# A change to a kernel

A Trainium2 kernel in raw Bass. Each change is traced through the code before it is run; then its result is given, and at the end why.

## The inputs

The reference program's inputs, by name, type and shape:

~~~text
x: float32 [32, 112, 256]
ctx_768: float32 [32, 375, 192]
L0_xattn_Wq: float32 [256, 512]
L0_xattn_Wk: float32 [192, 512]
L0_xattn_Wv: float32 [192, 512]
L0_xattn_Wout: float32 [512, 256]
L0_xattn_bout: float32 [256]
L0_ffn_Wr: float32 [256, 8]
L0_ffn_rb: float32 [8]
L0_ffn_W1: float32 [8, 256, 512]
L0_ffn_W2: float32 [8, 512, 256]
L0_ffn_W3: float32 [8, 256, 512]
L0_ffn_Ws1: float32 [256, 512]
L0_ffn_Ws2: float32 [512, 256]
L0_ffn_Ws3: float32 [256, 512]
~~~

## The kernel

This version passes the check below. Parts that the changes do not touch are left out, as marked.

~~~python
from contextlib import ExitStack
import concourse.bass as bass
from concourse import mybir
F32 = mybir.dt.float32
F32R = mybir.dt.float32r
U32 = mybir.dt.uint32
ALU = mybir.AluOpType
ACT = mybir.ActivationFunctionType
AX = mybir.AxisListType
EPS = 1e-5
def wait(eng, sem, count):
    if not isinstance(count, int) or count > 0:
        eng.wait_ge(sem, count)
# ... lines 14 to 38 left out
        before = among(PROLOGUE)
    else:
        before = among(PROLOGUE) - ("w" in kinds) + among(names_of(1, False)) * p
# ... lines 42 to 76 left out
def build(nc, x, ctx, Wq, Wk, Wv, Wout, bout, Wr, rb, W1, W2, W3, Ws1, Ws2, Ws3, out):
    B, N, D = x.shape
# ... lines 79 to 83 left out
    E, _, H = W1.shape
    TOKENS = B * N
# ... lines 86 to 88 left out
    PAIRS = B // 2
# ... lines 90 to 93 left out
    TILES = TOKENS // 128
    CHUNK = 512
    CHUNKS = TOKENS // CHUNK
    TC = CHUNK // 128
    MH = H // 128
    PIECES = 6
    DONE_TILES = 2
# ... lines 101 to 110 left out
    sem = lambda name: top.enter_context(nc.semaphore(name))
    with top:
        stage = sb("stage", [128, 4096])
        w_hi1 = sb("w_hi1", [128, PIECES * 512], F32R)
# ... lines 115 to 130 left out
        bank = [banks[i // 2][:, i % 2, :] for i in range(8)]
# ... lines 132 to 148 left out
def attention(nc, g):
    (x, ctx, Wq, Wk, Wv, Wout, bout, Ws1, Ws2, Ws3) = (g[k] for k in "x ctx Wq Wk Wv Wout bout Ws1 Ws2 Ws3".split())
    (N, D, M, ME, INNER, HEADS, DH, KR, KT, CT, PAIRS, N2, QSCALE) = (
        g[k] for k in "N D M ME INNER HEADS DH KR KT CT PAIRS N2 QSCALE".split())
    (stage, w_hi1, w_lo1, ident, bank, banks, weights_in, bout_in, x1, x1_stored, sw_hi, x1_dram, load_expert, shared_piece) = (
        g[k] for k in "stage w_hi1 w_lo1 ident bank banks weights_in bout_in x1 x1_stored sw_hi x1_dram load_expert shared_piece".split())
    (x1_first, xn2, stats2, mean_var2, var_eps2, rstd2, minus_half2, eps2, firstT_hi, firstT_lo, second_bias) = (
        g[k] for k in "x1_first xn2 stats2 mean_var2 var_eps2 rstd2 minus_half2 eps2 firstT_hi firstT_lo second_bias".split())
    (wr, rb_sb, wr_split, first_logits, router_in, W1, W2, W3, Wr, rb, PIECES, TC, CHUNK, E) = (
        g[k] for k in "wr rb_sb wr_split first_logits router_in W1 W2 W3 Wr rb PIECES TC CHUNK E".split())
    (wsplit, half_in, half_hi, half_lo, stage_free, HALVES, sw_ready) = (
        g[k] for k in "wsplit half_in half_hi half_lo stage_free HALVES sw_ready".split())
    outf, z_first, DONE_TILES, H, MH, x1_second, first_rows = (
# ... lines 162 to 165 left out
    sem = lambda name: own.enter_context(nc.semaphore(name))
    with own:
# ... lines 168 to 200 left out
        sil = [stage[:, 3072 + i * 512:3584 + i * 512] for i in range(2)]
        hid = [ctx_in[i][:].rearrange("p t c -> p (t c)")[:, 0:512] for i in range(2)]
        hT_hi, hT_lo = [[w[:, i, :].rearrange("p (m n) -> p m n", m=MH) for i in range(2)] for w in (wk_hi, wk_lo)]
# ... lines 204 to 271 left out
        def _(sp):
# ... lines 273 to 315 left out
            def body(p, two_more=True):
                first = isinstance(p, int) and p == 0
# ... lines 318 to 366 left out
        def _(pool):
# ... lines 368 to 386 left out
            def split_values(name, b, n_hi, n_v, at_v):
# ... lines 388 to 394 left out
                pool.tensor_tensor(v_both[b][:, t, :, 1, :], raw, v_both[b][:, t, :, 0, :].bitcast(F32),
                                   ALU.subtract).then_inc(v_ready, 1)
            def add_bout(i, n):
                pool.wait_ge(res_loaded[i], 16 * n)
                pool.tensor_tensor(x_res[i][:], x_res[i][:], bout_sb[:], ALU.add).then_inc(res_biased, 1)
            def split_piece(h, m):
# ... lines 401 to 403 left out
                pool.tensor_tensor(raw.bitcast(F32R), raw, hi.bitcast(F32), ALU.subtract).then_inc(half_lo, 1)
            def lo_of_weights(p, m):
# ... lines 406 to 408 left out
                for j in (2 * m, 2 * m + 1):
                    cols = slice(j * 512, (j + 1) * 512)
                    pool.wait_ge(sw_hi, j + 1)
                    pool.tensor_tensor(w_lo1[:, cols], shared_piece(j), w_hi1[:, cols].bitcast(F32),
                                       ALU.subtract).then_inc(sw_ready, 1)
# ... lines 414 to 422 left out
            def normalise(p, s):
                two = slice(2 * (s % 2), 2 * (s % 2) + 2)
                pool.wait_ge(inv_ready, 8 * p + s + 1)
                pool.tensor_tensor(probs[:, two, :], probs[:, two, :],
                                   inv_sum[:, 2 * s:2 * s + 2].rearrange("p (e o) -> p e o", o=1).to_broadcast([N, 2, M]),
                                   ALU.mult).then_inc(probs_ready, 1)
            def first_rstd_of():
                pool.wait_ge(norm_consts2, 2)
                pool.wait_ge(first_var, 1)
                pool.tensor_tensor(var_eps2[:], mean_var2[:, :, 1], eps2[:], ALU.add).then_inc(first_var_eps, 1)
                pool.wait_ge(first_var_eps, 1)
                pool.tensor_tensor(rstd2[:], var_eps2[:], minus_half2[:], ALU.pow).then_inc(first_rstd, 1)
            def second_rstd_of():
                pool.wait_ge(second_var, 1)
                pool.tensor_tensor(var_eps2[:], mean_var2[:, :, 1], eps2[:], ALU.add).then_inc(second_var_eps, 1)
# ... lines 438 to 443 left out
            def body(p):
                first = isinstance(p, int) and p == 0
# ... lines 446 to 492 left out
            pool.tensor_tensor(second_bias[:], mean_var2[:, :, 0], rstd2[:], ALU.mult).then_inc(second_product, 1)
            pool.wait_ge(second_product, 1)
            pool.tensor_scalar(second_bias[:], second_bias[:], -1.0, None, ALU.mult).then_inc(second_bias_ready, 1)
            pool.wait_ge(second_bias_ready, 1)
        @block.scalar
        def _(act):
# ... lines 499 to 505 left out
            def unit(n_made, name, b, ps, n_v=None, at_v=None):
                act.wait_ge(unit_made, n_made)
                if name[0] == "x":
                    act.activation(xT_hi[:], ps[:, 0:2 * N2].rearrange("p (k n) -> p k n", k=2),
                                   ACT.Copy).then_inc(unit_hi, 1)
                elif name[0] == "t":
                    act.activation(firstT_hi[:, int(name[1]), :], ps[:], ACT.Copy).then_inc(unit_hi, 1)
                elif name[0] == "q":
                    act.activation(q_hi[:, heads_of(name), :, :], ps_q(ps), ACT.Copy).then_inc(unit_hi, 1)
                elif name[0] == "k":
                    act.activation(k_hi[b][:, int(name[1]), :], ps[:, 0:ME], ACT.Copy).then_inc(unit_hi, 1)
                elif name[0] == "v":
                    wait(act, v_ready, n_v - 2)
                    act.activation(v_raw[at_v][:], ps[0:KR, :], ACT.Copy).then_inc(unit_hi, 1)
# ... lines 520 to 526 left out
            def ctx_hi(i, n, p=None):
# ... lines 528 to 530 left out
                act.activation(cT_hi[i][:], ctx_in[i][:], ACT.Copy).then_inc(ctx_hi_ready[i], 1)
# ... lines 532 to 543 left out
            def copy_cross(p, s):
                act.wait_ge(o_made, 8 * p + s + 1)
                act.activation(o_cross[:], o_parts(O_BANK)[64:128, :, 0, :], ACT.Copy).then_inc(cross_ready, 1)
            def high_of_sums(p, s):
                act.wait_ge(sum_ready, 8 * p + s + 1)
                act.activation(oT_hi[s // 4][:, s % 4, :], o_sum, ACT.Copy).then_inc(o_hi_ready, 1)
            def hi_of_piece(h, m):
                act.wait_ge(half_in, 48 * (h + 1))
                act.activation(stage[:, m * 512:(m + 1) * 512].bitcast(F32R), stage[:, 1536 + m * 512:2048 + m * 512],
                               ACT.Copy).then_inc(half_hi, 1)
            def hi_of_weights(p, m):
# ... lines 555 to 558 left out
                for j in (2 * m, 2 * m + 1):
                    act.activation(w_hi1[:, j * 512:(j + 1) * 512], shared_piece(j), ACT.Copy).then_inc(sw_hi, 1)
            def shared_unit(p, name):
# ... lines 562 to 564 left out
                if name[0] == "g":
                    act.activation(sil[t % 2], ps[:], ACT.Silu).then_inc(unit_hi, 1)
                else:
                    act.activation(hT_hi[t % 2], ps.rearrange("p (m n) -> p m n", m=MH), ACT.Copy).then_inc(unit_hi, 1)
# ... lines 569 to 576 left out
            def high_of_probs(p, s):
                act.wait_ge(pT_made, 8 * p + s + 1)
                wait(act, o_made, 8 * p + s - 1)
                act.activation(pT_hi[:, s % 2, :, :, :],
                               PT_BANKS[0:KR, :, 0:KT * N].rearrange("p e (t n) -> p t e n", t=KT),
                               ACT.Copy).then_inc(pT_hi_ready, 1)
            def exponential(p, s, e):
                h = 2 * s + e
                act.wait_ge(max_ready, 8 * p + s + 1)
                wait(act, pT_made, 8 * p + s - 1)
                act.activation(probs[:, h % 4, :], S_BANKS[0:N, e, 0:M], ACT.Exp, bias=neg_max[:, h:h + 1],
                               accum_out=row_sum[:, h:h + 1]).then_inc(exp_ready, 1)
            def body(p):
                first = isinstance(p, int) and p == 0
# ... lines 591 to 658 left out
                if isinstance(p, int) and p == 0:
                    act.wait_ge(router_in, 32)
                    act.activation(wr_split[:, :, 0:E], wr[:], ACT.Copy).then_inc(wr_hi_ready, 1)
# ... lines 662 to 731 left out
        def _(dve):
            def statistics(n):
                wait(dve, rstd_ready, n - 1)
# ... lines 735 to 750 left out
            def unit(n_hi, name, b, ps):
                dve.wait_ge(unit_hi, n_hi)
                if name[0] == "x":
                    dve.tensor_tensor(xT_lo[:], ps[:, 0:2 * N2].rearrange("p (k n) -> p k n", k=2),
                                      xT_hi[:].bitcast(F32), ALU.subtract).then_inc(unit_done, 1)
                elif name[0] == "t":
                    dve.tensor_tensor(firstT_lo[:, int(name[1]), :], ps[:], firstT_hi[:, int(name[1]), :].bitcast(F32),
                                      ALU.subtract).then_inc(unit_done, 1)
                elif name[0] == "q":
                    heads = heads_of(name)
                    dve.tensor_tensor(q_lo[:, heads, :, :], ps_q(ps), q_hi[:, heads, :, :].bitcast(F32),
                                      ALU.subtract).then_inc(unit_done, 1)
                elif name[0] == "k":
                    m = int(name[1])
                    dve.tensor_tensor(k_lo[b][:, m, :], ps[:, 0:ME], k_hi[b][:, m, :].bitcast(F32),
                                      ALU.subtract).then_inc(unit_done, 1)
            def residual(count, i, n_res, n_store, ps):
                dve.wait_ge(unit_made, count)
                dve.wait_ge(res_biased, n_res)
                wait(dve, x1_stored[i], 16 * (n_store + i))
                dve.tensor_tensor(x1[i][:], ps[0:N, 0:D], x_res[i][:], ALU.add).then_inc(unit_done, 1)
            def ctx_lo(i, n):
                dve.wait_ge(ctx_hi_ready[i], n)
                dve.tensor_tensor(cT_lo[i][:], ctx_in[i][:], cT_hi[i][:].bitcast(F32),
                                  ALU.subtract).then_inc(ctx_lo_ready[i], 1)
# ... lines 776 to 789 left out
            def shared_unit(p, name, ps):
                t = int(name[1])
                if name[0] == "u":
                    dve.wait_ge(unit_made, unit_count(p, True, name))
                    dve.wait_ge(unit_hi, split_count(p, True, f"g{t}"))
                    dve.tensor_tensor(hid[t % 2], ps[:], sil[t % 2], ALU.mult).then_inc(unit_done, 1)
                elif name[0] == "h":
                    dve.wait_ge(unit_hi, split_count(p, True, name))
                    dve.tensor_tensor(hT_lo[t % 2], ps.rearrange("p (m n) -> p m n", m=MH), hT_hi[t % 2].bitcast(F32),
                                      ALU.subtract).then_inc(unit_done, 1)
                else:
                    dve.wait_ge(unit_made, unit_count(p, True, name))
                    dve.tensor_tensor(x1_first[:, t, :], x1_first[:, t, :], ps[:, 0:D], ALU.add).then_inc(unit_done, 1)
# ... lines 803 to 823 left out
            def low_of_probs(p, s):
                dve.wait_ge(pT_hi_ready, 8 * p + s + 1)
                dve.tensor_tensor(pT_lo[:, s % 2, :, :, :],
                                  PT_BANKS[0:KR, :, 0:KT * N].rearrange("p e (t n) -> p t e n", t=KT),
                                  pT_hi[:, s % 2, :, :, :].bitcast(F32), ALU.subtract).then_inc(pT_ready, 1)
# ... lines 829 to 831 left out
            def add_cross(p, s):
                dve.wait_ge(cross_ready, 8 * p + s + 1)
                dve.tensor_tensor(o_most[:], o_parts(O_BANK)[0:DH, :, 1, :], o_cross[:], ALU.add).then_inc(most_ready, 1)
# ... lines 835 to 840 left out
            def low_of_sums(p, s):
                dve.wait_ge(o_hi_ready, 8 * p + s + 1)
                dve.tensor_tensor(oT_lo[s // 4][:, s % 4, :], o_sum, oT_hi[s // 4][:, s % 4, :].bitcast(F32),
                                  ALU.subtract).then_inc(o_ready, 1)
# ... lines 845 to 860 left out
            def low_of_router():
                dve.wait_ge(wr_hi_ready, 1)
                dve.tensor_tensor(wr_split[:, :, E:], wr[:], wr_split[:, :, 0:E].bitcast(F32), ALU.subtract).then_inc(wr_ready, 1)
            def body(p):
                first = isinstance(p, int) and p == 0
# ... lines 866 to 1014 left out
        def _(pe):
# ... lines 1016 to 1023 left out
            def open_unit(name, ps, before):
# ... lines 1025 to 1027 left out
                if name[0] == "k":
                    cols = heads_cols(name)
# ... lines 1030 to 1050 left out
            def unit(name, ps, before):
# ... lines 1052 to 1062 left out
                elif name[0] == "q":
                    for m in range(2):
                        cols = slice((2 * int(name[1]) + m) * 128, (2 * int(name[1]) + m + 1) * 128)
# ... lines 1066 to 1107 left out
            def shared_down(p, t):
# ... lines 1109 to 1113 left out
                cols = [slice(2048 + m * D, 2048 + (m + 1) * D) for m in range(MH)]
# ... lines 1115 to 1156 left out
            def scores(p, last, s):
# ... lines 1158 to 1163 left out
                wait(pe, exp_ready, 16 * p + 2 * s)
# ... lines 1165 to 1170 left out
            def sums(p, s):
# ... lines 1172 to 1175 left out
                wait(pe, o_ready, 8 * p + s)
# ... lines 1177 to 1183 left out
            def turn_probs(p, s):
                pe.wait_ge(probs_ready, 8 * p + s + 1)
                wait(pe, pT_ready, 8 * p + s)
# ... lines 1187 to 1191 left out
            def body(p):
                first = isinstance(p, int) and p == 0
# ... lines 1194 to 1302 left out
def experts(nc, g):
    (outf, x1_dram, wsplit, xs_dram, HALVES, ROW, CAP, TOKENS) = (
        g[k] for k in "outf x1_dram wsplit xs_dram HALVES ROW CAP TOKENS".split())
    PAIRS, wr_split, first_logits, rb_sb, x1_stored, first_x, first_rows, z_first, DONE_TILES, x1_second = (
# ... lines 1307 to 1309 left out
    (D, E, H, TILES, CHUNK, CHUNKS, TC, MH, PIECES, RSCALE) = (
        g[k] for k in "D E H TILES CHUNK CHUNKS TC MH PIECES RSCALE".split())
    (stage, w_hi1, w_lo1, ident, bank) = (g[k] for k in "stage w_hi1 w_lo1 ident bank".split())
    BLOCK = 128
    BLOCKS = (2 * TOKENS - 1) // BLOCK + E
    SHARED_FIRST = TILES - DONE_TILES
    STEPS = [("S", t) for t in range(DONE_TILES, TILES)] + [("R", j) for j in range(BLOCKS)]
    LAST = len(STEPS)
    RANK_STEPS = [3 * c + 1 for c in range(CHUNKS)]
    SLOT = PIECES * 1024
# ... lines 1320 to 1324 left out
    sem = lambda name: own.enter_context(nc.semaphore(name))
    with own:
        ring = sb("ring", [128, 2 * SLOT + TILES * D], F32R)
        acc = ring[:, 2 * SLOT:2 * SLOT + TILES * D].bitcast(F32).rearrange("p (t d) -> p t d", d=D)
# ... lines 1329 to 1333 left out
        hT_hi = [sb(f"hT_hi{i}", [128, MH, BLOCK], F32R) for i in range(2)]
        hT_lo = [sb(f"hT_lo{i}", [128, MH, BLOCK], F32R) for i in range(2)]
# ... lines 1336 to 1341 left out
        FREE = TC * 2 * ROW
        sil = [stage[:, FREE + i * H:FREE + (i + 1) * H] for i in range(2)]
        hid = [sb(f"hid{i}", [128, H]) for i in range(2)]
# ... lines 1345 to 1353 left out
        both = sb("both", [128, TILES, E], F32R)
        both_sum = sb("both_sum", [128, E])
        seen = sb("seen", [128, CHUNKS + 1, E], F32R)
        at = sb("at", [128, TC, E])
# ... lines 1358 to 1363 left out
        dump, earlier = sb("dump", [128, BLOCKS + 1]), sb("earlier", [128, BLOCKS + 1])
# ... lines 1365 to 1384 left out
        A3, A1, HT, YB, XB = bank[0:2], bank[2:4], bank[4], bank[5], bank[6:8]
        x1_loaded = [sem(f"x1_loaded{c}") for c in range(CHUNKS)]
# ... lines 1387 to 1397 left out
        chosen_ready, chosen_exp, shares_ready = sem("chosen_ready"), sem("chosen_exp"), sem("shares_ready")
        z_stored = sem("z_stored")
        a3_made, a1_made, sil_ready, hid_ready = sem("a3_made"), sem("a1_made"), sem("sil_ready"), sem("hid_ready")
        t_made, h_hi_ready, h_ready = sem("t_made"), sem("h_hi_ready"), sem("h_ready")
        y_made, y_added, y_copied = sem("y_made"), sem("y_added"), sem("y_copied")
        xg_in = [sem(f"xg_in{i}") for i in range(4)]
        to_row_ready = sem("to_row_ready")
        xr_made, xr_hi_ready, xr_ready = sem("xr_made"), sem("xr_hi_ready"), sem("xr_ready")
# ... lines 1406 to 1417 stand in the diff
            return sum(kind == "R" for kind, _ in STEPS[:g])
        def step_of(j):
            return SHARED_FIRST + j
        block = own.enter_context(nc.Block())
        @block.sync
        def _(sp):
            x1_rows = x1_dram.rearrange("(t p) d -> p t d", p=128)
            for c in [2, 0, 1] + list(range(3, CHUNKS)):
                if c == CHUNKS - 1:
                    for i in range(2):
                        sp.wait_ge(x1_stored[i], 16 * (PAIRS + i))
                ts = slice(max(c * TC, DONE_TILES), (c + 1) * TC)
                sp.dma_start(acc[:, ts, :], x1_rows[:, ts, :]).then_inc(x1_loaded[c], 16)
            def fill(e):
                for k in range(2):
                    cols = slice((e % 3) * SLOT + k * SLOT // 2, (e % 3) * SLOT + (k + 1) * SLOT // 2)
                    sp.dma_start(ring[:, cols].bitcast(F32).rearrange("p (m n) -> p m n", m=PIECES),
                                 wsplit[2 * e + k].rearrange("m p n -> p m n")).then_inc(ring_in, 16)
            def store_z(c):
                ts = slice(max(c * TC, DONE_TILES), (c + 1) * TC)
                sp.wait_ge(y_added, TC * (c + 1) - DONE_TILES)
                sp.dma_start(z_rows[:, ts, :], acc[:, ts, :]).then_inc(z_stored, 16)
# ... lines 1440 to 1447 left out
            for e in range(E):
                end = sp.value_load(row_end[0:1, e:e + 1], min_val=0, max_val=E * CAP - BLOCK)
                sp.dma_start(xs_dram[bass.ds(end, BLOCK), :], zero_row[:]).then_inc(padded, 16)
# ... lines 1451 to 1453 left out
            for i in range(3):
                sp.wait_ge(scattered[i], 16 * 2 * TC * ((CHUNKS + 2 - i) // 3))
            for j in range(AHEAD):
                row = sp.value_load(from_row[0:1, j:j + 1], min_val=0, max_val=E * CAP - BLOCK)
                sp.dma_start(xg[j][:], xs_dram[bass.ds(row, BLOCK), :]).then_inc(xg_in[j], 16)
            for c in range(5, CHUNKS):
                store_z(c)
            sp.wait_ge(z_stored, 16 * CHUNKS)
            for e in range(2, E):
                sp.wait_ge(ring_in, 32 * e)
                if e > 2:
                    sp.wait_ge(y_made, sp.value_load(ring_free[0:1, e - 2:e - 1], min_val=1, max_val=LAST))
# ... lines 1466 to 1469 left out
        def _(pool):
            def rstd_of(c):
                pool.wait_ge(var_ready, c - 1)
                pool.wait_ge(xn_ready, TC * (c - 1))
                pool.tensor_scalar(var_eps[:], mean_var[:, :, 1], EPS, 1.0, ALU.add, ALU.mult).then_inc(var_eps_ready, 1)
# ... lines 1475 to 1477 left out
                pool.tensor_tensor(nbias[:], mean_var[:, :, 0], rstd[:], ALU.mult).then_inc(nbias_half, 1)
                pool.wait_ge(nbias_half, c - 1)
                pool.tensor_scalar(nbias[:], nbias[:], -1.0, None, ALU.mult).then_inc(rstd_ready, 1)
# ... lines 1481 to 1509 left out
            def scatter_rows(c):
# ... lines 1511 to 1517 left out
                for i in range(2):
                    for t in range(TC):
                        n = i * TC + t
                        if n in SCATTER_STEPS:
                            pool.wait_ge(hid_ready, RANK_STEPS[c] + SCATTER_STEPS[n] + 1)
# ... lines 1523 to 1526 left out
            def scatter_y(j):
# ... lines 1528 to 1535 left out
                if j == 0:
                    pool.wait_ge(z_stored, 16 * CHUNKS)
                pool.wait_ge(y_copied, j + 1)
                pool.indirect_dma_start(
                    out=outf[:, :], out_offset=bass.IndirectOffsetOnAxis(ap=to_row[:, j:j + 1], axis=0),
                    in_=y_sb[j % 4], in_offset=None, bounds_check=TOKENS - 1, oob_is_err=False,
                    compute_op=ALU.add).then_inc(y_out[j % 2], 16)
# ... lines 1543 to 1550 left out
            for c in range(CHUNKS):
                exp_of(c)
                if c + 2 < CHUNKS:
                    rstd_of(c + 2)
                scatter_rows(c)
                if c + 2 < CHUNKS:
                    ids(c + 2)
            pool.wait_ge(plan_ready, 1)
            for j in range(BLOCKS):
                scatter_y(j)
        @block.scalar
        def _(act):
# ... lines 1563 to 1575 stand in the diff
                act.activation(hT_hi[g % 2][:], HT[:].rearrange("p (m n) -> p m n", m=MH), ACT.Copy).then_inc(h_hi_ready, 1)
            def copy_y(g):
                j = STEPS[g][1]
                act.wait_ge(y_made, g + 1)
                wait(act, y_out[j % 2], 16 * (j // 2 - 1))
                act.wait_ge(to_row_ready, j + 1)
                act.activation(y_sb[j % 4], YB[:, 0:D], ACT.Copy, scale=share[:, j:j + 1]).then_inc(y_copied, 1)
            def hi_of_block(j):
                act.wait_ge(xr_made, j + 1)
                if j >= 2:
                    act.wait_ge(a1_made, step_of(j - 2) + 1)
                act.activation(xr_hi[j % 2][:], XB[j % 2][:, 0:2 * BLOCK].rearrange("p (k n) -> p k n", k=2),
                               ACT.Copy).then_inc(xr_hi_ready, 1)
            def gather(j):
                act.wait_ge(xr_made, j - 3)
                act.wait_ge(to_row_ready, j - 3)
                row = act.value_load(from_row[0:1, j:j + 1], min_val=0, max_val=E * CAP - BLOCK)
                act.dma_start(xg[j % 4][:], xs_dram[bass.ds(row, BLOCK), :]).then_inc(xg_in[j % 4], 16)
            def copies_of_first():
                for t in range(TC):
                    src = first_x[:, t, :].rearrange("p (o d) -> p o d", o=1).to_broadcast([128, 2, D])
                    act.activation(rows[0][:, t, :, 0:D], src, ACT.Copy).then_inc(rows_copied, 1)
            def normed(c):
                wait(act, rstd_ready, c - 1)
# ... lines 1600 to 1603 left out
                for t in range(TC):
                    x1_rows = acc[:, c * TC + t, :] if c > 1 else x1_second[:, t, :]
# ... lines 1606 to 1608 left out
            def hi_of_x(c):
                for k in range(2):
                    act.wait_ge(xT_made, 2 * (c - 1) + k + 1)
                    if c >= 2 and k == 0:
                        before = max([b for b in range(c) if XT_BUF[b] == XT_BUF[c]], default=None)
                        if before is not None:
                            act.wait_ge(a1_made, TC * (before + 1) - DONE_TILES)
                    act.activation(xT_hi[c][:, k, :], XB[k][:], ACT.Copy).then_inc(xT_hi_ready, 1)
# ... lines 1617 to 1640 left out
        def _(dve):
            links = [0]
            def statistics(c):
                dve.wait_ge(x1_loaded[c], 16)
# ... lines 1645 to 1648 left out
                wait(dve, rstd_ready, c - 2)
# ... lines 1650 to 1652 left out
            def lo_of_x(c):
                for k in range(2):
                    dve.wait_ge(xT_hi_ready, 2 * (c - 1) + k + 1)
                    dve.tensor_tensor(xT_lo[c][:, k, :], XB[k][:], xT_hi[c][:, k, :].bitcast(F32),
                                      ALU.subtract).then_inc(xT_ready, 1)
# ... lines 1658 to 1661 left out
            def take_picks(c):
                ts = slice(c * TC, (c + 1) * TC)
                wait(dve, logits_made, c)
                src = (XB[0] if c > 0 else first_logits)[:, 0:TC * 2 * E].rearrange("p (t e) -> p t e", e=2 * E)
                linked(dve.tensor_scalar(part[:], src[:, :, E:], RSCALE, None, ALU.mult))
                dve.scalar_tensor_tensor(logits[:, ts, :], src[:, :, 0:E], RSCALE, part[:],
                                         ALU.mult, ALU.add).then_inc(logits_ready, 1)
# ... lines 1669 to 1686 left out
                dve.tensor_tensor(seen[:, c + 1, :], seen[:, c, :].bitcast(F32), both_sum[:],
                                  ALU.add).then_inc(both_ready, 1)
            def take_slots(c):
                ts = slice(c * TC, (c + 1) * TC)
# ... lines 1691 to 1695 left out
                dve.tensor_tensor(rows[c % 3][:, :, :, D + 1].rearrange("p t i -> p i t"), chosen_e[:],
                                  total_inv[:].rearrange("p (o t) -> p o t", o=1).to_broadcast([128, 2, TC]),
                                  ALU.mult).then_inc(shares_ready, 1)
                dve.wait_ge(ranks_made, c + 1)
                dve.tensor_tensor(at[:], XB[1][:, 0:TC * E].rearrange("p (t e) -> p t e", t=TC),
                                  base_e[:].rearrange("p (o e) -> p o e", o=1).to_broadcast([128, TC, E]),
                                  ALU.add).then_inc(ranks_read, 1)
# ... lines 1703 to 1707 left out
                dve.tensor_copy(slot_u[:, :, ts], slot_f[:]).then_inc(slots_ready, 1)
            def plan_experts():
# ... lines 1710 to 1712 left out
                dve.tensor_tensor(row_end[:], count[:], base_e[:], ALU.add).then_inc(ends_ready, 1)
# ... lines 1714 to 1732 left out
            def plan_sums():
                dve.tensor_reduce(expert1[:], past[:], AX.X, ALU.add)
                for n in range(3):
                    last = dve.tensor_reduce(of_block[:, n, :], past_of[:, n], AX.X, ALU.add)
                linked(last)
            def plan_rows():
                dve.tensor_scalar(last_row[:], blocks_f[:, E - 1:E], float(BLOCK), float((E - 1) * CAP - BLOCK),
                                  ALU.mult, ALU.add)
                dve.tensor_scalar(ring_at[:], of_block[:, 0, :], float(SLOT), None, ALU.mult)
                dve.tensor_scalar(ring_need[:], expert1[:], 32.0, None, ALU.mult)
                dve.tensor_scalar(ring_free[:], blocks_up[:], float(SHARED_FIRST), None, ALU.add)
                dve.tensor_tensor(within[:], iota_j[:], of_block[:, 1, :], ALU.subtract)
                linked(dve.tensor_scalar(first_row[:], expert1[:], float(CAP), -float(CAP), ALU.mult, ALU.add))
                dve.scalar_tensor_tensor(row_f[:], within[:], float(BLOCK), first_row[:], ALU.mult, ALU.add)
                linked(dve.scalar_tensor_tensor(left[:], within[:], -float(BLOCK), of_block[:, 2, :], ALU.mult, ALU.add))
                dve.tensor_scalar(from_row[:], row_f[:], last_row[:, 0:1], None, ALU.min)
                linked(dve.scalar_tensor_tensor(must_f[:, 1:BLOCKS], within[:, 1:BLOCKS], 0.0, earlier[:, 0:BLOCKS - 1],
                                                ALU.is_le, ALU.add))
                dve.tensor_scalar(must_land[:, 1:BLOCKS], must_f[:, 1:BLOCKS], 16.0, None, ALU.mult)
                dve.scalar_tensor_tensor(outside[:], left[:], iota_p[:, 0:1], dump[:, 0:BLOCKS], ALU.is_le,
                                         ALU.mult).then_inc(plan_ready, 1)
            def take_chosen(c):
                ts = slice(c * TC, (c + 1) * TC)
                linked(dve.tensor_tensor(picked[:], pick[:, :, ts, :],
                                         logits[:, ts, :].rearrange("p (o t) e -> p o t e", o=1).to_broadcast([128, 2, TC, E]),
                                         ALU.mult))
                linked(dve.tensor_reduce(chosen[:], picked[:], AX.X, ALU.add))
                linked(dve.tensor_tensor(most[:], chosen[:, 0, :], chosen[:, 1, :], ALU.max))
                dve.tensor_tensor(chosen[:], chosen[:],
                                  most[:].rearrange("p (o t) -> p o t", o=1).to_broadcast([128, 2, TC]),
                                  ALU.subtract).then_inc(chosen_ready, 1)
            def hidden(g):
                dve.wait_ge(sil_ready, g + 1)
# ... lines 1766 to 1778 stand in the diff
            def lo_of_block(j):
                dve.wait_ge(xr_hi_ready, j + 1)
                dve.tensor_tensor(xr_lo[j % 2][:], XB[j % 2][:, 0:2 * BLOCK].rearrange("p (k n) -> p k n", k=2),
                                  xr_hi[j % 2][:].bitcast(F32), ALU.subtract).then_inc(xr_ready, 1)
            def rows_of_block(j):
# ... lines 1784 to 1804 stand in the diff
                if 0 <= j < BLOCKS:
                    lo_of_block(j)
                    rows_of_block(j)
                if g < SHARED_FIRST:
                    c, at_step = (g + 3) // 3, (g + 1) % 3
                    if at_step == 0:
                        if c < CHUNKS:
                            take_picks(c)
                    elif at_step == 1:
                        if c < CHUNKS:
                            lo_of_x(c)
                        if 0 <= c - 1 < CHUNKS:
                            take_chosen(c - 1)
                    elif c + 1 < CHUNKS:
# ... lines 1819 to 1828 left out
        @block.tensor
        def _(pe):
            ring_off = {}
            def six(o, xs, ws):
                for k in range(2):
                    (hi, lo), (whi, wlo) = xs[k], ws[k]
                    pe.matmul(o, hi, whi, start=(k == 0), stop=False)
                    pe.matmul(o, hi, wlo, start=False, stop=False)
# ... lines 1837 to 1848 stand in the diff
                return last
            def tokens(g):
                n = STEPS[g][1]
                return [(xr_hi[n % 2][:, k, :], xr_lo[n % 2][:, k, :]) for k in range(2)]
            def weights_up(g, first):
                off = ring_off[STEPS[g][1]]
                at = [k * SLOT // 2 + (0 if first else H) for k in range(2)]
                return [(ring[:, bass.ds(off + a, H)], ring[:, bass.ds(off + a + 3 * H, H)]) for a in at]
            def weights_down(g, m):
                off = ring_off[STEPS[g][1]]
                a = (m // 2) * SLOT // 2 + 2 * H + (m % 2) * D
                return ring[:, bass.ds(off + a, D)], ring[:, bass.ds(off + a + 3 * H, D)]
            def up3(g):
                kind, n = STEPS[g]
                if kind == "R":
                    pe.wait_ge(xr_ready, n + 1)
# ... lines 1865 to 1904 stand in the diff
                wait(pe, y_copied, routed_done(g))
                ws = [weights_down(g, m) for m in range(MH)]
                for n in range(2):
                    for m in range(MH):
                        pe.matmul(YB[:, 0:D], hT_hi[g % 2][:, m, :], ws[m][n], start=(m == 0 and n == 0), stop=False)
                pe.wait_ge(h_ready, g + 1)
                for m in range(MH):
                    mm = pe.matmul(YB[:, 0:D], hT_lo[g % 2][:, m, :], ws[m][0], start=False, stop=(m == MH - 1))
                mm.then_inc(y_made, 1)
            def turn_block(j):
                pe.wait_ge(xg_in[j % 4], 16 * (j // 4 + 1))
                wait(pe, xr_ready, j - 1)
                if j < 2:
                    pe.wait_ge(plan_ready, 1)
                for k in range(2):
                    mm = pe.transpose(XB[j % 2][:, k * BLOCK:(k + 1) * BLOCK], xg[j % 4][:, k * 128:(k + 1) * 128], ident[:])
                mm.then_inc(xr_made, 1)
            def turn_rows(c):
                pe.wait_ge(xn_ready, TC * c)
                wait(pe, xT_ready, 2 * (c - 1))
                wait(pe, logits_ready, c)
                wait(pe, ranks_read, c - 1)
# ... lines 1927 to 1931 left out
            def router(c):
                pe.wait_ge(xT_ready, 2 * c)
                for t in range(TC):
                    tok = slice(t * 128, (t + 1) * 128)
                    for k in range(2):
                        for hl, v in enumerate((xT_hi[c], xT_lo[c])):
# ... lines 1938 to 1940 left out
            def ranks(c):
                pe.wait_ge(both_ready, c + 1)
                wait(pe, xT_ready, 2 * min(c + 1, CHUNKS - 1))
# ... lines 1944 to 1948 left out
                for t in range(TC - 1):
                    pe.matmul(o[:, (t + 1) * E:TC * E].rearrange("p (t e) -> p t e", e=E), ones[:],
                              both[:, b + t:b + t + 1, :].to_broadcast([128, TC - 1 - t, E]), start=False, stop=False)
                pe.matmul(o[:, 0:TC * E].rearrange("p (t e) -> p t e", e=E), ones[:],
                          seen[:, c:c + 1, :].to_broadcast([128, TC, E]), start=False, stop=True).then_inc(ranks_made, 1)
            def counts():
                pe.wait_ge(logits_ready, CHUNKS)
                pe.matmul(XB[0][:, 0:E], ones[:], seen[:, CHUNKS, :], start=True, stop=True).then_inc(counts_made, 1)
# ... lines 1957 to 1962 stand in the diff
                    up1(g)
                j = g + 2 - SHARED_FIRST
                if 0 <= j < BLOCKS:
                    turn_block(j)
                if g < SHARED_FIRST:
                    c, at_step = (g + 3) // 3, (g + 1) % 3
                    if at_step == 1 and c < CHUNKS:
                        turn_rows(c)
                    if at_step == 2 and c < CHUNKS:
                        router(c)
                    if g in RANK_STEPS:
                        ranks(RANK_STEPS.index(g))
                        if g == RANK_STEPS[-1]:
                            counts()
                if g + 1 < LAST and STEPS[g + 1][0] == "R":
                    n = STEPS[g + 1][1]
# ... lines 1979 to 1986 stand in the diff
        'L0_ffn_Wr', 'L0_ffn_rb', 'L0_ffn_W1', 'L0_ffn_W2', 'L0_ffn_W3', 'L0_ffn_Ws1', 'L0_ffn_Ws2', 'L0_ffn_Ws3']
def kernel(**inputs):
    import numpy as _np
    import concourse.bacc as _bacc
    from concourse import mybir as _mybir
    from concourse.bass_utils import run_bass_kernel_spmd as _run
    nc = _bacc.Bacc("TRN2", target_bir_lowering=False, num_devices=1)
    arrays, args = {}, []
# ... lines 1995 to 2009 left out
~~~

## The check

Each version is built for the chip and then run in the instruction-level simulator with its race detector on. The run must end, and the outputs must be finite and agree with the reference within bounds. A version can fail by a data race, a semaphore race, a deadlock, NaN or inf, wrong values, a read of memory that it has not written, or a refusal by the build. The simulator fills memory that was never written with NaN and refuses most reads of bytes that still belong to an earlier tile.

## Change 1, to the kernel above

~~~diff
--- before.py
+++ after.py
@@ -1406,12 +1406,21 @@
         landed, y_out = sem("landed"), [sem(f"y_out{i}") for i in range(2)]
         ring_in, zero_ready, padded = sem("ring_in"), sem("zero_ready"), sem("padded")
         PAIR = 2 * BLOCK
-        shT_hi, shT_lo = ([t[:].rearrange("p m n -> p (m n)").rearrange("p (m n) -> p m n", m=2) for t in ts]
-                          for ts in (hT_hi, hT_lo))
-        YS = [HT[:, 0:D], YB[:, 0:D]]
-        def pair_of(u):
-            t = DONE_TILES + 2 * (u // 2)
-            return t // TC, slice((t % TC) * BLOCK, (t % TC) * BLOCK + PAIR)
+        shT_hi, shT_lo = ([t[:].rearrange("p m n -> p (m n)") for t in ts] for ts in (hT_hi, hT_lo))
+        SUMS = [A3[1], HT, A1[1], YB]
+        def chunk_of(u):
+            return (u + DONE_TILES) // TC
+        def tiles_of(c):
+            return range(TC * c if c else DONE_TILES, TC * (c + 1))
+        def sum_of(i):
+            return SUMS[i][:, 0:D]
+        def parts_of(u):
+            if chunk_of(u) == 0:
+                return [(i, 2 * u + m, slice(m * PAIR + i * BLOCK, m * PAIR + (i + 1) * BLOCK))
+                        for i in range(2) for m in range(2)]
+            return [(i, (u - DONE_TILES) % MH, slice(i * BLOCK, (i + 1) * BLOCK)) for i in range(TC)]
+        def up_bank(g):
+            return g % 2 if g >= SHARED_FIRST else 0
         def shared_done(g):
             return sum(kind == "S" for kind, _ in STEPS[:g])
         def routed_done(g):
@@ -1563,13 +1572,12 @@
             def silu(g):
                 act.wait_ge(a3_made, g + 1)
                 wait(act, hid_ready, g - 1)
-                act.activation(sil[g % 2], A3[g % 2][:], ACT.Silu).then_inc(sil_ready, 1)
+                act.activation(sil[g % 2], A3[up_bank(g)][:], ACT.Silu).then_inc(sil_ready, 1)
             def hi_of_hidden(g):
                 if g < SHARED_FIRST:
                     act.wait_ge(hid_ready, g + 1)
-                    wait(act, y_made, 2 * (g // 2))
-                    act.activation(shT_hi[g % 2], hid[g % 2][:].rearrange("p (m n) -> p m n", m=2),
-                                   ACT.Copy).then_inc(h_hi_ready, 1)
+                    wait(act, y_made, g - 1)
+                    act.activation(shT_hi[g % 2], hid[g % 2][:], ACT.Copy).then_inc(h_hi_ready, 1)
                     return
                 act.wait_ge(t_made, routed_done(g) + 1)
                 wait(act, y_made, max(g - 1, SHARED_FIRST))
@@ -1766,13 +1774,13 @@
                 dve.wait_ge(a1_made, g + 1)
                 wait(dve, h_ready, g - 1)
                 wait(dve, t_made, routed_done(max(g - 1, 0)))
-                dve.tensor_tensor(hid[g % 2][:], A1[g % 2][:], sil[g % 2], ALU.mult).then_inc(hid_ready, 1)
+                dve.tensor_tensor(hid[g % 2][:], A1[up_bank(g)][:], sil[g % 2], ALU.mult).then_inc(hid_ready, 1)
             def lo_of_hidden(g):
                 dve.wait_ge(h_hi_ready, g + 1)
                 if g < SHARED_FIRST:
-                    wait(dve, y_made, 2 * (g // 2))
-                    dve.tensor_tensor(shT_lo[g % 2], hid[g % 2][:].rearrange("p (m n) -> p m n", m=2),
-                                      shT_hi[g % 2].bitcast(F32), ALU.subtract).then_inc(h_ready, 1)
+                    wait(dve, y_made, g - 1)
+                    dve.tensor_tensor(shT_lo[g % 2], hid[g % 2][:], shT_hi[g % 2].bitcast(F32),
+                                      ALU.subtract).then_inc(h_ready, 1)
                     return
                 dve.tensor_tensor(hT_lo[g % 2][:], HT[:].rearrange("p (m n) -> p m n", m=MH),
                                   hT_hi[g % 2][:].bitcast(F32), ALU.subtract).then_inc(h_ready, 1)
@@ -1784,21 +1792,22 @@
                 dve.wait_ge(xg_in[j % 4], 16 * (j // 4 + 1))
                 dve.tensor_tensor(to_row[:, j:j + 1], xg[j % 4][:, D:D + 1].bitcast(U32), outside[:, j:j + 1], ALU.max)
                 dve.tensor_copy(share[:, j:j + 1], xg[j % 4][:, D + 1:D + 2]).then_inc(to_row_ready, 1)
-            def add_y(g):
-                t = STEPS[g][1]
-                if t < 2 * TC:
-                    dve.wait_ge(x1_loaded[t // TC], 16)
-                dve.wait_ge(y_made, g + 1)
-                dve.tensor_tensor(acc[:, t, :], acc[:, t, :], YS[g % 2], ALU.add).then_inc(y_added, 1)
+            def add_y(c):
+                if c < 2:
+                    dve.wait_ge(x1_loaded[c], 16)
+                dve.wait_ge(y_made, TC * (c + 1) - DONE_TILES)
+                for i, t in enumerate(tiles_of(c)):
+                    dve.tensor_tensor(acc[:, t, :], acc[:, t, :], sum_of(i), ALU.add).then_inc(y_added, 1)
             dve.wait_ge(consts, 1)
             dve.wait_ge(seen_zero, 1)
             take_picks(0)
             for g in range(LAST + 2):
-                if g % 2 and 3 <= g <= SHARED_FIRST + 1:
-                    add_y(g - 3)
-                    add_y(g - 2)
                 if 1 <= g <= LAST:
                     lo_of_hidden(g - 1)
+                if g == SHARED_FIRST:
+                    add_y(CHUNKS - 1)
+                elif 3 <= g < SHARED_FIRST and chunk_of(g - 1) > chunk_of(g - 2):
+                    add_y(chunk_of(g - 2))
                 if g < LAST:
                     hidden(g)
                 j = g + 2 - SHARED_FIRST
@@ -1837,12 +1846,13 @@
                     mm = pe.matmul(o, lo, whi, start=False, stop=(k == 1))
                 return mm
             def up_shared(o, u, first):
-                c, at = pair_of(u)
-                for mm in range(2):
+                c = chunk_of(u)
+                at = slice(0, CHUNK) if c else slice(DONE_TILES * BLOCK, CHUNK)
+                for mm, m in enumerate([(u - DONE_TILES) % MH] if c else [2 * u, 2 * u + 1]):
                     for k in range(2):
-                        base = 1024 - 1024 * first + k * H + (2 * (u % 2) + mm) * 128
+                        base = 1024 - 1024 * first + k * H + m * 128
                         whi, wlo = w_hi1[:, base:base + 128], w_lo1[:, base:base + 128]
-                        ps = o[:, mm * PAIR:(mm + 1) * PAIR]
+                        ps = o[:, 0:CHUNK] if c else o[:, mm * PAIR:(mm + 1) * PAIR]
                         pe.matmul(ps, whi, xT_hi[c][:, k, at], start=(k == 0), stop=False)
                         pe.matmul(ps, whi, xT_lo[c][:, k, at], start=False, stop=False)
                         last = pe.matmul(ps, wlo, xT_hi[c][:, k, at], start=False, stop=(k == 1))
@@ -1865,40 +1875,43 @@
                     pe.wait_ge(ring_in, pe.value_load(ring_need[0:1, n:n + 1], min_val=32, max_val=32 * E))
                 elif n % TC == 0 and n > 0:
                     pe.wait_ge(xT_ready, 2 * (n // TC))
-                wait(pe, sil_ready, g - 1)
+                wait(pe, sil_ready, g - 1 if g > SHARED_FIRST else g)
+                if g == SHARED_FIRST + 1:
+                    pe.wait_ge(y_added, SHARED_FIRST - 3)
                 if kind == "S":
-                    up_shared(A3[g % 2], g, False).then_inc(a3_made, 1)
+                    up_shared(A3[0], g, False).then_inc(a3_made, 1)
                     return
-                six(A3[g % 2][:], tokens(g), weights_up(g, False)).then_inc(a3_made, 1)
+                six(A3[up_bank(g)][:], tokens(g), weights_up(g, False)).then_inc(a3_made, 1)
             def up1(g):
-                wait(pe, hid_ready, g - 1)
+                wait(pe, hid_ready, g - 1 if g > SHARED_FIRST else g)
+                if g == SHARED_FIRST + 1:
+                    pe.wait_ge(y_added, SHARED_FIRST - 1)
                 if STEPS[g][0] == "S":
-                    up_shared(A1[g % 2], g, True).then_inc(a1_made, 1)
+                    up_shared(A1[0], g, True).then_inc(a1_made, 1)
                     return
-                six(A1[g % 2][:], tokens(g), weights_up(g, True)).then_inc(a1_made, 1)
+                six(A1[up_bank(g)][:], tokens(g), weights_up(g, True)).then_inc(a1_made, 1)
             def turn(g):
                 pe.wait_ge(hid_ready, g + 1)
                 wait(pe, h_ready, g)
                 if g == SHARED_FIRST:
-                    pe.wait_ge(y_added, SHARED_FIRST)
+                    pe.wait_ge(y_added, SHARED_FIRST - 2)
                 for m in range(MH):
                     mm = pe.transpose(HT[:, m * BLOCK:(m + 1) * BLOCK], hid[g % 2][:, m * BLOCK:(m + 1) * BLOCK], ident[:])
                 mm.then_inc(t_made, 1)
-            def down_shared(q):
-                pe.wait_ge(h_hi_ready, 2 * q + 2)
-                wait(pe, y_added, 2 * q)
-                cols = [slice(2048 + m * D, 2048 + (m + 1) * D) for m in range(MH)]
-                tiles = [slice(i * BLOCK, (i + 1) * BLOCK) for i in range(2)]
-                for i, at in enumerate(tiles):
+            def down_shared(u):
+                c = chunk_of(u)
+                pe.wait_ge(h_hi_ready, u + 1)
+                if c:
+                    pe.wait_ge(y_added, TC * c - DONE_TILES)
+                for i, m, at in parts_of(u):
+                    cols = slice(2048 + m * D, 2048 + (m + 1) * D)
                     for n, w in enumerate((w_hi1, w_lo1)):
-                        for m in range(MH):
-                            pe.matmul(YS[i], shT_hi[m // 2][:, m % 2, at], w[:, cols[m]], start=(n == 0 and m == 0), stop=False)
-                pe.wait_ge(h_ready, 2 * q + 2)
-                for i, at in enumerate(tiles):
-                    for m in range(MH):
-                        mm = pe.matmul(YS[i], shT_lo[m // 2][:, m % 2, at], w_hi1[:, cols[m]], start=False,
-                                       stop=(m == MH - 1))
-                    mm.then_inc(y_made, 1)
+                        pe.matmul(sum_of(i), shT_hi[u % 2][:, at], w[:, cols], start=(m == 0 and n == 0), stop=False)
+                pe.wait_ge(h_ready, u + 1)
+                for i, m, at in parts_of(u):
+                    cols = slice(2048 + m * D, 2048 + (m + 1) * D)
+                    mm = pe.matmul(sum_of(i), shT_lo[u % 2][:, at], w_hi1[:, cols], start=False, stop=(m == MH - 1))
+                mm.then_inc(y_made, 1)
             def down(g):
                 pe.wait_ge(h_hi_ready, g + 1)
                 wait(pe, y_added, shared_done(g))
@@ -1957,6 +1970,10 @@
             for g in range(LAST + 1):
                 if g < LAST:
                     up3(g)
+                if 2 <= g <= SHARED_FIRST:
+                    down_shared(g - 2)
+                if g == SHARED_FIRST:
+                    down_shared(g - 1)
                 if g > SHARED_FIRST:
                     turn(g - 1)
                 if g < LAST:
@@ -1979,8 +1996,6 @@
                     if n == 0:
                         pe.wait_ge(plan_ready, 1)
                     ring_off[n] = pe.value_load(ring_at[0:1, n:n + 1], min_val=0, max_val=2 * SLOT)
-                if 2 <= g <= SHARED_FIRST and g % 2 == 0:
-                    down_shared(g // 2 - 1)
                 if g > SHARED_FIRST:
                     down(g - 1)
 _INS = ['x', 'ctx_768', 'L0_xattn_Wq', 'L0_xattn_Wk', 'L0_xattn_Wv', 'L0_xattn_Wout', 'L0_xattn_bout',
~~~

### Trace

1. Hunks, in order.
- Helpers: `shT_hi`/`shT_lo` become flat [128, 512] views. `SUMS = [A3[1], HT, A1[1], YB]` (banks 1, 4, 3, 5) replaces `YS`. `chunk_of`, `tiles_of`, `parts_of` and `up_bank` are new.
- ACT: `silu` reads `A3[up_bank(g)]`; the shared `hi_of_hidden` waits `y_made` at g-1.
- DVE: `hidden` reads `A1[up_bank(g)]`; the shared `lo_of_hidden` waits g-1; `add_y` goes by chunk and is moved in the loop.
- PE: `up_shared` streams 512 tokens for one hidden slice when c > 0. `up3`, `up1` and `turn` have new waits. `down_shared` goes by step, moves between `up3` and `up1`, and runs twice at g = SHARED_FIRST (SF below).

2. Index coverage. `chunk_of(u)=(u+2)//4`: u=0,1 give chunk 0; u=2..5 give chunk 1; SF = 4*CHUNKS-2, so SF-1 is in chunk CHUNKS-1. Chunk 0 holds tiles 2,3, and u=0 takes m=0,1, u=1 takes m=2,3. For c > 0, `(u - DONE_TILES) % MH` at u=2..5 gives 0,1,2,3, and each step covers four tiles. Every (tile, m) pair appears once.

3. Are layouts consistent between up and down? In chunk 0, `ps` is cols mm*256..+256 with tokens 256:512 of the chunk, so tile i of slice m sits at `m * PAIR + i * BLOCK`, as `parts_of` has it. For c > 0 the columns are the 512 tokens and tile i sits at i*128. The weight base `1024 - 1024 * first + k * H + m * 128` equals the old one with the old slice number. A moving width of 512 and an output of 512 fp32 fill one bank, the limit in the Trainium skill's TensorE page. The flat views hold 4*128 = 512 columns, matching `hid`.

4. Do accumulation groups open over several steps survive? The Trainium skill's PSUM page says a first matmul clears the bits of the whole bank on the quadrants it writes, so two open groups that both start must not share a bank and quadrant. Here each tile i has its own bank. `start=(m == 0 and n == 0)` fires once per tile per chunk: u=0 for chunk 0, u=4c-2 otherwise. `stop` comes at m=3 on the lo product. During shared steps up products use only `A3[0]` and `A1[0]`, and transposes, router and ranks use XB. In chunk 0 the two halves of `A3[0]` are complete one after the other, so the second clear costs no sum. The groups hold.

5. Single up banks. `up3(g)` for g <= SF waits `sil_ready` >= g, so `silu(g-1)` has read A3[0]. `up1(g)` waits `hid_ready` >= g, so `hidden(g-1)` has read A1[0]. At g=SF (even) `up_bank` is 0 and both waits still use g. At SF+1 bank 1 is used, and at SF+2 the wait g-1 = SF+1 covers `silu(SF)` on bank 0. Covered.

6. Double buffers. `hi_of_hidden(u)` overwrites shT_hi[u%2], last read by `down_shared(u-2)`, whose final matmul brings `y_made` to u-1. Matmuls complete in order, so `wait(act, y_made, g - 1)` suffices; the lo side has the same wait. `hidden(g)` rewrites hid[g%2] under `h_ready` >= g-1, after both readers of g-2. For the first routed step, hT_hi[0] waits `max(g-1, SF)` = SF, meaning all shared downs. `hT_lo` follows through `h_hi_ready`, closing the handover.

7. Sums being read while PE writes. `add_y(c)` waits `y_made` 4(c+1)-2. For c=0: 2, after u=0,1. For c=1: 6, after u=2..5. Next, `down_shared` in chunk c waits `y_added` 4c-2: 2 at u=2, 6 at u=6. Adds total 2+4*(CHUNKS-1) = SF, agreeing with `down`'s `shared_done(g)` = SF and with `store_z`. Total `y_made` is also SF, so `copy_y(g)` at g+1 still counts correctly.

8. Handover in the last chunk. Before it there are SF-4 adds. Reads go A3[1], HT, A1[1], YB at SF-3, SF-2, SF-1, SF. `up3(SF+1)` writes A3[1] after SF-3; `turn(SF)` writes HT after SF-2; `up1(SF+1)` writes A1[1] after SF-1; `down(SF)` writes YB after SF. Each wait matches its position in `SUMS`.

9. Could the tighter order close a cycle? First trip: PE g=2 runs `up3(2)` (`sil_ready` 2, `xT_ready` 2), `down_shared(0)` (`h_hi_ready` 1, `h_ready` 1), `up1(2)` (`hid_ready` 2). Those need only up work of g=0,1 and DVE trips up to 1, beside the transposes of `turn_rows(1)` and ACT's own work up to g=1. PE g=3 does `down_shared(1)`, giving `y_made` 2. DVE g=3 does `lo_of_hidden(2)` (needs `hid_ready` 3 through ACT, and `y_made` 1), then `add_y(0)`. PE g=4 does `down_shared(2)` with `y_added` 2.
Middle: DVE g=4c-1 adds chunk c-1 after PE's `down_shared(4c-3)` of the same trip; PE needs it at trip 4c. No cycle.
Last: PE g=SF runs `up3(SF)`, `down_shared(SF-2)`, `down_shared(SF-1)`. The latter needs `hi_of_hidden(SF-1)` (`hid_ready` SF, `y_made` SF-2) and `lo_of_hidden(SF-1)`, first in DVE trip SF. `add_y(CHUNKS-1)` follows, then `hidden(SF)` waits for `up1(SF)`, which needs only `hid_ready` SF.

10. The ACT loop body is left out. If it issues `hi_of_block(2)` before `hi_of_hidden(SF-1)`, the former would wait for `turn_block(2)`, which PE issues after `down_shared(SF-1)`. The printed lines do not show that order, so this remains a small risk. `hi_of_x` waits `a1_made` for a chunk's last up step, a count unchanged by the edit.

11. Are `acc` reads and writes ordered? For c < 2, `add_y` waits `x1_loaded[c]`; for later chunks `statistics(c)` waited on DVE earlier. For c > 1, `normed(c)` reads `acc` before the transposes feeding the up products, so `y_made` follows it. In `store_z(c)` the chunk-end count 4(c+1)-2 is reached only after that chunk's last add.

12. Operands. `add_y` reads one PSUM input and one SBUF input on DVE, legal. GpSimd touches no new bank. All `SUMS` members exist before line 1406. The removed `pair_of` and `YS` have no printed reader left. The removed wait pairs in `down_shared` are replaced by u+1 counts.

13. Weighing: no fault appears in the printed lines. The riskiest new access is the reuse of A3[1] and A1[1] by routed step SF+1, closed by `pe.wait_ge(y_added, SHARED_FIRST - 3)` and `pe.wait_ge(y_added, SHARED_FIRST - 1)`. The residual doubt is the unseen ACT order. The forecast is that the version should pass.

Verdict before the run: it passes the check (chance of passing: 88 in 100).

### Result

The version passed the check. It also gave the right result on a Trainium2 chip.

## Why change 1 passed

A near version failed with a data race:

~~~text
PsumBankConflict: PSUM bank conflict (core 0): PE WRITE(banks0) and the earlier DVE READ(banks0) both use PSUM bank 1, partitions 0-31, and nothing orders them: the earlier instruction is DVE instruction #1301 and engine PE is only synchronized with DVE instructions through #1284.
Prior Instruction I-6620 : DVE TensorTensor wait:S[y_made]>=2 out=[dt.float32@ring_set+12800:[[19456, 128], [1, 256]]] in=[dt.float32@ring_set+12800:[[19456, 128], [1, 256]], dt.float32@banks0_set+512:[[1024, 128], [1, 256]]] op=AluOpType.add  update:S[y_added]++1
[cut]
~~~

From that version to this one:

~~~diff
--- before.py
+++ after.py
@@ -1413,6 +1413,6 @@
         def tiles_of(c):
             return range(TC * c if c else DONE_TILES, TC * (c + 1))
-        def sum_of(c, i):
-            return SUMS[i][:, (c % 2) * D:(c % 2 + 1) * D]
+        def sum_of(i):
+            return SUMS[i][:, 0:D]
         def parts_of(u):
             if chunk_of(u) == 0:
@@ -1798,5 +1798,5 @@
                 dve.wait_ge(y_made, TC * (c + 1) - DONE_TILES)
                 for i, t in enumerate(tiles_of(c)):
-                    dve.tensor_tensor(acc[:, t, :], acc[:, t, :], sum_of(c, i), ALU.add).then_inc(y_added, 1)
+                    dve.tensor_tensor(acc[:, t, :], acc[:, t, :], sum_of(i), ALU.add).then_inc(y_added, 1)
             dve.wait_ge(consts, 1)
             dve.wait_ge(seen_zero, 1)
@@ -1902,14 +1902,14 @@
                 c = chunk_of(u)
                 pe.wait_ge(h_hi_ready, u + 1)
-                if c >= 2:
-                    pe.wait_ge(y_added, TC * (c - 1) - DONE_TILES)
+                if c:
+                    pe.wait_ge(y_added, TC * c - DONE_TILES)
                 for i, m, at in parts_of(u):
                     cols = slice(2048 + m * D, 2048 + (m + 1) * D)
                     for n, w in enumerate((w_hi1, w_lo1)):
-                        pe.matmul(sum_of(c, i), shT_hi[u % 2][:, at], w[:, cols], start=(m == 0 and n == 0), stop=False)
+                        pe.matmul(sum_of(i), shT_hi[u % 2][:, at], w[:, cols], start=(m == 0 and n == 0), stop=False)
                 pe.wait_ge(h_ready, u + 1)
                 for i, m, at in parts_of(u):
                     cols = slice(2048 + m * D, 2048 + (m + 1) * D)
-                    mm = pe.matmul(sum_of(c, i), shT_lo[u % 2][:, at], w_hi1[:, cols], start=False, stop=(m == MH - 1))
+                    mm = pe.matmul(sum_of(i), shT_lo[u % 2][:, at], w_hi1[:, cols], start=False, stop=(m == MH - 1))
                 mm.then_inc(y_made, 1)
             def down(g):
~~~

The easiest place to break is the reuse of the four sum banks from one chunk to the next. `SUMS = [A3[1], HT, A1[1], YB]` gives one bank per tile, and DVE's `add_y(c)` reads them while PE could already start chunk c+1. In `down_shared` the line `pe.wait_ge(y_added, TC * c - DONE_TILES)` asks for 2 adds before chunk 1 and 6 before chunk 2, which are all the adds of the chunks before. So no PE write meets a DVE read.

The near version put odd chunks in the other 256 columns, `(c % 2) * D`, and waited only for `TC * (c - 1) - DONE_TILES`, from c = 2 on; chunk 1 had no such wait. The message shows `y_made` >= 2, so the read is `add_y(0)`, at `banks0_set+512`, the first columns of bank 1, which is `A3[1]`. The conflicting PE write is likely chunk 1's first down matmul into the other half. The bytes differ but the bank does not; the PSUM page says disjoint columns of one bank and quadrant still collide.

At the handover to routed steps, `y_added` >= SF-3, SF-2, SF-1 and SF (SF = `SHARED_FIRST`) guard banks 1, 4, 3 and 5.

The trace in hindsight. The forecast was right. Step 7 decided it, with `y_added` 2 at u=2 and 6 at u=6; steps 4 and 8 support it. Step 13 ranks the routed reuse of A3[1] and A1[1] as riskiest, but the near version broke at the chunk 0 to 1 reuse that step 7 had closed. Step 9 says "Those need only up work of g=0,1 and DVE trips up to 1"; `hid_ready` 2 and `h_ready` 1 fit that. Step 10 rested on the left-out ACT loop body, and step 11 leaned on the left-out place where DVE calls `statistics` (its `x1_loaded` wait is printed) and on left-out lines of `normed`; the pass settles both doubts for the check.

To carry over. When PSUM sums stay open over several steps and another engine drains them, check that the first matmul of the next group waits for every read of that bank; disjoint columns of one bank do not replace that wait.
